# A change to a kernel

A Trainium2 kernel in Tile for eight cores. Each change is traced through the code before it is run; then its result is given, and at the end why.

## The inputs

From the reference program:

~~~python
kernel_name = 'mk_xattn_ffn_d1_seqx_r4_e438a9'
~~~

The reference program's inputs, by name, type and shape, before any split over the cores:

~~~text
x: bfloat16 [8, 512, 256]
ctx_1024: bfloat16 [8, 512, 256]
L0_xattn_Wq: bfloat16 [256, 256]
L0_xattn_bq: bfloat16 [256]
L0_xattn_Wk: bfloat16 [256, 256]
L0_xattn_bk: bfloat16 [256]
L0_xattn_Wv: bfloat16 [256, 256]
L0_xattn_bv: bfloat16 [256]
L0_xattn_gamma: bfloat16 [256]
L0_xattn_beta: bfloat16 [256]
L0_ffn_gate_w: bfloat16 [8, 256]
L0_ffn_expert_w: bfloat16 [8, 256, 256]
~~~

## The kernel

This version passes the check below.

~~~python
from concourse import mybir
BF = mybir.dt.bfloat16
F32 = mybir.dt.float32
I32 = mybir.dt.int32
ALU = mybir.AluOpType
AF = mybir.ActivationFunctionType
ET = mybir.EngineType
def input_shard_spec():
    sp = (("core_a", "core_b", "hbm"), None, None)
    return {"x": sp, "ctx_1024": sp}
def kernel(tc, ins, outs):
    nc = tc.nc
    with (
        tc.sbuf_pool(name="const", bufs=1) as cp,
        tc.sbuf_pool(name="work", bufs=2) as wp,
        tc.sbuf_pool(name="ptile", bufs=4) as pp,
        tc.psum_pool(name="spsum", bufs=2) as sp,
        tc.psum_pool(name="apsum", bufs=1) as ap_,
        tc.psum_pool(name="mpsum", bufs=3) as mp,
        tc.manual_schedule(engines={ET.Pool}),
    ):
        _body(tc, nc, ins, outs[0], cp, wp, pp, sp, ap_, mp)
def _body(tc, nc, ins, out, cp, wp, pp, sp, ap_, mp):
    x, ctx = ins["x"], ins["ctx_1024"]
    x_sb = cp.tile([128, 4, 256], BF, name="x_sb")
    ctxT = cp.tile([128, 2, 512], BF, name="ctxT")
    wk = cp.tile([128, 2, 256], BF, name="wk")
    wq = cp.tile([128, 2, 256], BF, name="wq")
    wkT = cp.tile([128, 2, 256], BF, name="wkT")
    wqT = cp.tile([128, 2, 256], BF, name="wqT")
    wvT = cp.tile([128, 2, 256], BF, name="wvT")
    weT = cp.tile([128, 2, 2048], BF, name="weT")
    rows = cp.tile([1, 3, 256], BF, name="rows")
    gb = cp.tile([128, 2, 256], BF, name="gb")
    gw = cp.tile([8, 256], BF, name="gw")
    xr = x[0].rearrange("(c p) f -> p c f", p=128)
    nc.sync.dma_start(out=x_sb[:, 0, :], in_=xr[:, 0, :])
    nc.scalar.dma_start(out=wk[:], in_=ins["L0_xattn_Wk"][:, :].rearrange("(b p) i -> p b i", p=128))
    nc.sync.dma_start_transpose(out=ctxT[:], in_=ctx[0])
    nc.scalar.dma_start(out=wq[:], in_=ins["L0_xattn_Wq"][:, :].rearrange("(b p) i -> p b i", p=128))
    nc.scalar.dma_start(out=x_sb[:, 1:4, :], in_=xr[:, 1:4, :])
    nc.sync.dma_start_transpose(out=wvT[:], in_=ins["L0_xattn_Wv"][:, :])
    nc.sync.dma_start_transpose(out=weT[:], in_=ins["L0_ffn_expert_w"][:, :, :].rearrange("e f h -> (e f) h"))
    onesm = cp.tile([128, 128], BF, name="onesm")
    ident = cp.tile([128, 128], BF, name="ident")
    negI = cp.tile([128, 128], BF, name="negI")
    mhalf = cp.tile([128, 1], F32, name="mhalf")
    iota8 = cp.tile([128, 8], F32, name="iota8")
    iotai = cp.tile([128, 9], I32, name="iotai")
    pbit = cp.tile([128, 1], I32, name="pbit")
    mask = cp.tile([128, 2], F32, name="mask")
    V = cp.tile([128, 4, 16, 32], BF, name="V")
    nc.vector.memset(onesm[:], 1.0)
    nc.gpsimd.affine_select(out=ident[:], in_=onesm[:], compare_op=ALU.is_equal, fill=0.0, base=0, pattern=[[-1, 128]], channel_multiplier=1)
    for i, n in enumerate(("L0_xattn_bk", "L0_xattn_bq", "L0_xattn_bv")):
        nc.gpsimd.dma_start(out=rows[:, i, :], in_=ins[n][:].unsqueeze(0))
    nc.gpsimd.iota(iotai[:, 0:8], [[1, 8]], base=0, channel_multiplier=0)
    nc.gpsimd.iota(iotai[:, 8:9], [[0, 1]], base=0, channel_multiplier=1)
    nc.vector.memset(mhalf[:], -0.5)
    nc.vector.tensor_scalar(out=pbit[:], in0=iotai[:, 8:9], scalar1=16, scalar2=None, op0=ALU.bitwise_and)
    nc.vector.tensor_scalar(out=mask[:, 1:2], in0=pbit[:], scalar1=1.0 / 16.0, scalar2=None, op0=ALU.mult)
    nc.vector.tensor_scalar(out=mask[:, 0:1], in0=pbit[:], scalar1=-1.0 / 16.0, scalar2=1.0, op0=ALU.mult, op1=ALU.add)
    nc.gpsimd.memset(V[:], 0.0)
    nc.gpsimd.memset(V[:, :, :, 16:17], 1.0)
    nc.gpsimd.dma_start(out=gw[:], in_=ins["L0_ffn_gate_w"][:, :])
    nc.gpsimd.dma_start(out=gb[:, 0, :], in_=ins["L0_xattn_gamma"][:].unsqueeze(0).to_broadcast([128, 256]))
    nc.gpsimd.dma_start(out=gb[:, 1, :], in_=ins["L0_xattn_beta"][:].unsqueeze(0).to_broadcast([128, 256]))
    xb = cp.tile([128, 4, 256], BF, name="xb")
    for c in range(4):
        nc.gpsimd.tensor_tensor(out=xb[:, c, :], in0=x_sb[:, c, :], in1=gb[:, 1, :], op=ALU.add)
    st1 = cp.tile([128, 4, 6], F32, name="st1")
    mv1 = cp.tile([128, 4, 2], F32, name="mv1")
    rs1 = cp.tile([128, 4], F32, name="rs1")
    xn = cp.tile([128, 4, 256], BF, name="xn")
    epsb = cp.tile([128, 1], F32, name="epsb")
    nc.vector.memset(epsb[:], 1e-5)
    nc.scalar.activation(out=mask[:, 0:1], in_=mask[:, 0:1], func=AF.Identity) if False else None
    def ln1(cs):
        lo, hi = cs[0], cs[-1] + 1
        for c in cs:
            nc.vector.bn_stats(st1[:, c, :], x_sb[:, c, :])
            nc.vector.bn_aggr(mv1[:, c, :], st1[:, c, :])
        nc.scalar.activation(out=rs1[:, lo:hi], in_=mv1[:, lo:hi, 1], func=AF.Ln, bias=epsb[:], scale=1.0)
        nc.scalar.activation(out=rs1[:, lo:hi], in_=rs1[:, lo:hi], func=AF.Exp, scale=-0.5)
        for c in cs:
            nc.vector.tensor_scalar(out=xn[:, c, :], in0=x_sb[:, c, :], scalar1=mv1[:, c, 0:1], scalar2=rs1[:, c : c + 1], op0=ALU.subtract, op1=ALU.mult)
    KT = cp.tile([128, 2, 512], BF, name="KT")
    QT = cp.tile([128, 2, 2, 512], BF, name="QT")
    xnT = cp.tile([128, 2, 512], BF, name="xnT")
    biasc = cp.tile([128, 4], F32, name="biasc")
    bqm = cp.tile([128, 2, 2], F32, name="bqm")
    gT = cp.tile([128, 2, 8], BF, name="gT")
    def wtr(dst, src, eng):
        ps = mp.tile([128, 2, 2, 128], BF, name="mT", tag="m")
        for kb in range(2):
            for b in range(2):
                nc.tensor.transpose(ps[:, kb, b, :], src[:, b, kb * 128 : (kb + 1) * 128], ident[:])
        if eng == "act":
            nc.scalar.activation(out=dst[:], in_=ps[:].rearrange("p k b o -> p k (b o)"), func=AF.Copy)
        else:
            nc.vector.tensor_copy(dst[:], ps[:].rearrange("p k b o -> p k (b o)"))
    def biases():
        bps = mp.tile([128, 512], F32, name="m")
        for i in range(2):
            for b in range(2):
                j = 2 * i + b
                nc.tensor.matmul(bps[:, j : j + 1], lhsT=rows[:, i, b * 128 : (b + 1) * 128], rhs=onesm[0:1, 0:1], start=True, stop=True, skip_group_check=True)
        nc.vector.tensor_copy(biasc[:], bps[:, 0:4])
        for b in range(2):
            nc.vector.tensor_scalar(out=bqm[:, b, :], in0=mask[:], scalar1=biasc[:, 2 + b : 3 + b], scalar2=None, op0=ALU.mult)
    def gates():
        gps = mp.tile([128, 512], F32, name="m")
        for b in range(2):
            nc.tensor.matmul(gps[:, b * 8 : b * 8 + 8], lhsT=gw[:, b * 128 : (b + 1) * 128], rhs=ident[0:8, 0:8], start=True, stop=True, skip_group_check=True)
        nc.vector.tensor_copy(gT[:], gps[:, 0:16].rearrange("p (b e) -> p b e", b=2))
        nc.vector.tensor_scalar(out=negI[:], in0=ident[:], scalar1=-1.0 / 256.0, scalar2=None, op0=ALU.mult)
    def kproj(b, k0, kn, eng):
        ps = mp.tile([128, 512], F32, name="m")
        for kb in range(2):
            nc.tensor.matmul(ps[:, 0:kn], lhsT=wkT[:, kb, b * 128 : (b + 1) * 128], rhs=ctxT[:, kb, k0 : k0 + kn], start=kb == 0, stop=kb == 1)
        if eng == "act":
            nc.scalar.activation(out=KT[:, b, k0 : k0 + kn], in_=ps[:, 0:kn], func=AF.Identity, bias=biasc[:, b : b + 1], scale=1.0)
        else:
            nc.vector.tensor_scalar(out=KT[:, b, k0 : k0 + kn], in0=ps[:, 0:kn], scalar1=biasc[:, b : b + 1], scalar2=None, op0=ALU.add)
    def xtr(cs):
        n = len(cs)
        ps = mp.tile([128, 2, 512], BF, name="mT2", tag="m")
        for i, c in enumerate(cs):
            for kb in range(2):
                nc.tensor.transpose(ps[:, kb, i * 128 : (i + 1) * 128], xn[:, c, kb * 128 : (kb + 1) * 128], ident[:])
        nc.vector.tensor_copy(xnT[:, :, cs[0] * 128 : (cs[-1] + 1) * 128], ps[:, :, 0 : n * 128])
    def qproj(b, q0, qn, eng0):
        ps = mp.tile([128, 512], F32, name="m")
        for kb in range(2):
            nc.tensor.matmul(ps[:, 0:qn], lhsT=wqT[:, kb, b * 128 : (b + 1) * 128], rhs=xnT[:, kb, q0 : q0 + qn], start=kb == 0, stop=kb == 1)
        for par in range(2):
            if eng0 == "act" and par == 0:
                nc.scalar.activation(out=QT[:, b, par, q0 : q0 + qn], in_=ps[:, 0:qn], func=AF.Identity, bias=bqm[:, b, par : par + 1], scale=mask[:, par : par + 1])
            else:
                nc.vector.tensor_scalar(out=QT[:, b, par, q0 : q0 + qn], in0=ps[:, 0:qn], scalar1=mask[:, par : par + 1], scalar2=bqm[:, b, par : par + 1], op0=ALU.mult, op1=ALU.add)
    def vproj(kc):
        ps = mp.tile([128, 512], F32, name="m")
        for kb in range(2):
            nc.tensor.matmul(ps[:, 0:256], lhsT=ctxT[:, kb, kc * 128 : (kc + 1) * 128], rhs=wvT[:, kb, :], start=kb == 0, stop=False)
        nc.tensor.matmul(ps[:, 0:256], lhsT=onesm[0:1, :], rhs=rows[:, 2, :], start=False, stop=True)
        nc.vector.tensor_copy(V[:, kc, :, 0:16], ps[:, 0:256].rearrange("p (h d) -> p h d", h=16))
    def qk_exp(c, kcs, q0, qn):
        b = c // 2
        S = sp.tile([128, 2, len(kcs), 2, qn], F32, name="S")
        for kk, kc in enumerate(kcs):
            for par in range(2):
                for gi in range(2):
                    g = 2 * (c % 2) + gi
                    nc.tensor.matmul(
                        S[:, gi, kk, par, :],
                        lhsT=KT[32 * g : 32 * g + 32, b, kc * 128 : (kc + 1) * 128],
                        rhs=QT[32 * g : 32 * g + 32, b, par, q0 : q0 + qn],
                        start=True, stop=True, skip_group_check=True,
                        tile_position=(32 * g, 0),
                    )
        P = pp.tile([128, 2, len(kcs), 2, qn], BF, name="P")
        nc.scalar.activation(out=P[:], in_=S[:], func=AF.Exp)
        return P
    def pv(acc, P, c, kcs, q0, qn):
        for kk, kc in enumerate(kcs):
            for hl in range(4):
                gi, par = hl // 2, hl % 2
                nc.tensor.matmul(acc[32 * hl : 32 * hl + 32, q0 : q0 + qn], lhsT=V[:, kc, 4 * c + hl, :], rhs=P[:, gi, kk, par, :], start=kc == 0, stop=kc == 3, tile_position=(0, 32 * hl), skip_group_check=True)
    def post(c, acc):
        zt = wp.tile([128, 16, 32], F32, name="zt")
        nc.vector.transpose(zt[:], acc[:].rearrange("p (r q) -> p q r", q=16))
        rec = wp.tile([128, 16], F32, name="rec")
        nc.vector.reciprocal(rec[:], zt[:, :, 16])
        z = wp.tile([128, 16, 16], BF, name="z")
        nc.vector.tensor_tensor(out=z[:], in0=zt[:, :, 0:16], in1=rec[:].unsqueeze(2).to_broadcast([128, 16, 16]), op=ALU.mult)
        y = wp.tile([128, 256], BF, name="y")
        nc.vector.tensor_tensor(out=y[:], in0=z[:].rearrange("p h d -> p (h d)"), in1=xn[:, c, :], op=ALU.add)
        s1 = wp.tile([128, 6], F32, name="s1")
        m1 = wp.tile([128, 2], F32, name="m1")
        r1 = wp.tile([128, 1], F32, name="r1")
        nc.vector.bn_stats(s1[:], y[:])
        nc.vector.bn_aggr(m1[:], s1[:])
        nc.vector.tensor_scalar_add(r1[:], m1[:, 1:2], 1e-5)
        nc.gpsimd.tensor_tensor(out=r1[:], in0=r1[:], in1=mhalf[:], op=ALU.pow)
        t = wp.tile([128, 256], F32, name="t")
        nc.vector.scalar_tensor_tensor(out=t[:], in0=y[:], scalar=m1[:, 0:1], in1=gb[:, 0, :], op0=ALU.subtract, op1=ALU.mult)
        x2 = wp.tile([128, 256], BF, name="x2")
        sm = wp.tile([128, 1], BF, name="sm")
        with nc.allow_low_precision(reason="row sum feeds a bf16 matmul operand"):
            nc.vector.scalar_tensor_tensor(out=x2[:], in0=t[:], scalar=r1[:], in1=xb[:, c, :], op0=ALU.mult, op1=ALU.add, accum_out=sm[:])
        ps = mp.tile([128, 512], F32, name="m")
        for kb in range(2):
            sl = ps[:, kb * 128 : (kb + 1) * 128]
            nc.tensor.matmul(sl, lhsT=x2[:, kb * 128 : (kb + 1) * 128], rhs=ident[:], start=True, stop=False, skip_group_check=True)
            nc.tensor.matmul(sl, lhsT=sm[:].to_broadcast([128, 128]), rhs=negI[:], start=False, stop=True, skip_group_check=True)
        x2T = wp.tile([128, 2, 128], BF, name="x2T")
        nc.vector.tensor_copy(x2T[:], ps[:, 0:256].rearrange("p (k q) -> p k q", k=2))
        gps = mp.tile([128, 512], F32, name="m")
        for kb in range(2):
            nc.tensor.matmul(gps[:, 0:8], lhsT=x2T[:, kb, :], rhs=gT[:, kb, :], start=kb == 0, stop=kb == 1)
        sc = wp.tile([128, 8], F32, name="sc")
        mx = wp.tile([128, 8], F32, name="mx")
        ix = wp.tile([128, 8], mybir.dt.uint32, name="ix")
        oh = wp.tile([128, 8], F32, name="oh")
        nc.vector.tensor_copy(sc[:], gps[:, 0:8])
        nc.vector.max(mx[:], sc[:])
        nc.vector.max_index(ix[:], mx[:], sc[:])
        nc.vector.tensor_scalar(out=oh[:], in0=iota8[:], scalar1=ix[:, 0:1], scalar2=None, op0=ALU.is_equal)
        s2 = wp.tile([128, 6], F32, name="s2")
        m2 = wp.tile([128, 2], F32, name="m2")
        r2 = wp.tile([128, 1], F32, name="r2")
        nc.vector.bn_stats(s2[:], x2[:])
        nc.vector.bn_aggr(m2[:], s2[:])
        nc.vector.tensor_scalar_add(r2[:], m2[:, 1:2], 1e-5)
        nc.gpsimd.tensor_tensor(out=r2[:], in0=r2[:], in1=mhalf[:], op=ALU.pow)
        sel = mp.tile([128, 512], F32, name="m")
        nc.tensor.matmul(sel[:, 0:256], lhsT=ident[:], rhs=x2[:], start=True, stop=False)
        for n in range(4):
            eps_ = mp.tile([128, 512], F32, name="m")
            for kb in range(2):
                nc.tensor.matmul(eps_[:], lhsT=x2T[:, kb, :], rhs=weT[:, kb, n * 512 : (n + 1) * 512], start=kb == 0, stop=kb == 1)
            tmp = wp.tile([128, 2, 256], BF, name="tmp")
            nc.vector.tensor_tensor(out=tmp[:], in0=eps_[:].rearrange("p (e f) -> p e f", e=2), in1=oh[:, 2 * n : 2 * n + 2].unsqueeze(2).to_broadcast([128, 2, 256]), op=ALU.mult)
            for i in range(2):
                nc.tensor.matmul(sel[:, 0:256], lhsT=ident[:], rhs=tmp[:, i, :], start=False, stop=(n == 3 and i == 1))
        mr = wp.tile([128, 1], F32, name="mr")
        xq = wp.tile([128, 256], BF, name="xq")
        nc.vector.tensor_tensor(out=mr[:], in0=m2[:, 0:1], in1=r2[:], op=ALU.mult)
        nc.vector.tensor_scalar(out=xq[:], in0=x2[:], scalar1=mr[:], scalar2=None, op0=ALU.subtract)
        o = wp.tile([128, 256], BF, name="o")
        nc.vector.scalar_tensor_tensor(out=o[:], in0=sel[:, 0:256], scalar=r2[:], in1=xq[:], op0=ALU.mult, op1=ALU.add)
        every = wp.tile([128, 8, 256], BF, name="every")
        with tc.collective(replica_groups=[list(range(8))], shared_outs=[every[:]], sems=1) as cc:
            (recv,) = cc.sems
            cc.remote_dma_broadcast_einops(every[:], o[:], remote_sem=recv, repeat="R p f -> S p R f")
            cc.wait_inc(recv, 16, acquire=[every[:]])
        nc.sync.dma_start(out=out[:, c * 128 : (c + 1) * 128, :].rearrange("r p f -> p r f"), in_=every[:])
    wtr(wkT, wk, "act")
    biases()
    ln1([0])
    wtr(wqT, wq, "act")
    kproj(0, 0, 256, "act")
    xtr([0])
    qproj(0, 0, 128, "act")
    ln1([1, 2, 3])
    tiles = [(0, (2 * kp, 2 * kp + 1), qq * 128, 128) for qq in range(4) for kp in range(2)]
    tiles += [(c, (kc,), qh * 256, 256) for c in range(1, 4) for qh in range(2) for kc in range(4)]
    accs = {}
    pend = []
    def drain_pv():
        P, (c, kcs, q0, qn) = pend.pop(0)
        if c not in accs:
            accs[c] = ap_.tile([128, 512], F32, name="acc")
        pv(accs[c], P, c, kcs, q0, qn)
        if kcs[-1] == 3 and q0 + qn == 512:
            post(c, accs[c])
    for n, (c, kcs, q0, qn) in enumerate(tiles):
        if n == 1:
            pass
        P = qk_exp(c, kcs, q0, qn)
        if n == 0:
            kproj(0, 256, 256, "dve")
            xtr([1, 2, 3])
            qproj(0, 128, 384, "dve")
            for kc in range(4):
                vproj(kc)
        if n == 3:
            iota8f = nc.vector.tensor_copy(iota8[:], iotai[:, 0:8])
            gates()
            kproj(1, 0, 512, "dve")
            qproj(1, 0, 512, "dve")
        pend.append((P, (c, kcs, q0, qn)))
        if len(pend) > 1:
            drain_pv()
    drain_pv()
~~~

## The check

Each version is built for the chip and then run in the instruction-level simulator with its race detector on. The run must end, and the outputs must be finite and agree with the reference within bounds. A version can fail by a data race, a semaphore race, a deadlock, NaN or inf, wrong values, a read of memory that it has not written, or a refusal by the build. The simulator fills memory that was never written with NaN and refuses most reads of bytes that still belong to an earlier tile. Tile gives a tile its slot at its first write; tiles of one tag take their slots in the order in which the code first writes them, while other ready work may be reordered; a deadlock over slots is found when the kernel is built. The race detector takes semaphore waits and drains, with what follows from them, as order. Queue order serves between TensorE's matmuls and transposes, except in the row-tile case below; on another engine it does not order a compute instruction's write after an earlier compute instruction's read, whatever the distance. It also counts as data races, when nothing orders them, two engines on one PSUM bank and 32-partition quadrant, reads included; two matmuls from different row tiles of one tiling mode into one bank and quadrant; and two Pool instructions in which different Q7 cores both read or both write the same 16 partitions, the cores being counted from each operand's start partition. A wait on an engine's compute instruction covers its earlier compute instructions. Most reads of SBUF or PSUM bytes last written under another tensor's name are refused, padding included.

## Change 1, to the kernel above

~~~diff
--- before.py
+++ after.py
@@ -2,9 +2,9 @@
 BF = mybir.dt.bfloat16
 F32 = mybir.dt.float32
 I32 = mybir.dt.int32
+U32 = mybir.dt.uint32
 ALU = mybir.AluOpType
 AF = mybir.ActivationFunctionType
-ET = mybir.EngineType
 def input_shard_spec():
     sp = (("core_a", "core_b", "hbm"), None, None)
     return {"x": sp, "ctx_1024": sp}
@@ -13,19 +13,18 @@
     with (
         tc.sbuf_pool(name="const", bufs=1) as cp,
         tc.sbuf_pool(name="work", bufs=2) as wp,
-        tc.sbuf_pool(name="ptile", bufs=4) as pp,
+        tc.sbuf_pool(name="ptile", bufs=8) as pp,
         tc.psum_pool(name="spsum", bufs=2) as sp,
         tc.psum_pool(name="apsum", bufs=1) as ap_,
-        tc.psum_pool(name="mpsum", bufs=3) as mp,
-        tc.manual_schedule(engines={ET.Pool}),
+        tc.psum_pool(name="xpsum", bufs=1) as xp,
+        tc.psum_pool(name="mpsum", bufs=2) as mp,
+        tc.manual_schedule(),
     ):
-        _body(tc, nc, ins, outs[0], cp, wp, pp, sp, ap_, mp)
-def _body(tc, nc, ins, out, cp, wp, pp, sp, ap_, mp):
+        _body(tc, nc, ins, outs[0], cp, wp, pp, sp, ap_, xp, mp)
+def _body(tc, nc, ins, out, cp, wp, pp, sp, ap_, xp, mp):
     x, ctx = ins["x"], ins["ctx_1024"]
     x_sb = cp.tile([128, 4, 256], BF, name="x_sb")
     ctxT = cp.tile([128, 2, 512], BF, name="ctxT")
-    wk = cp.tile([128, 2, 256], BF, name="wk")
-    wq = cp.tile([128, 2, 256], BF, name="wq")
     wkT = cp.tile([128, 2, 256], BF, name="wkT")
     wqT = cp.tile([128, 2, 256], BF, name="wqT")
     wvT = cp.tile([128, 2, 256], BF, name="wvT")
@@ -34,156 +33,169 @@
     gb = cp.tile([128, 2, 256], BF, name="gb")
     gw = cp.tile([8, 256], BF, name="gw")
     xr = x[0].rearrange("(c p) f -> p c f", p=128)
-    nc.sync.dma_start(out=x_sb[:, 0, :], in_=xr[:, 0, :])
-    nc.scalar.dma_start(out=wk[:], in_=ins["L0_xattn_Wk"][:, :].rearrange("(b p) i -> p b i", p=128))
+    nc.scalar.dma_start(out=x_sb[:, 0, :], in_=xr[:, 0, :])
     nc.sync.dma_start_transpose(out=ctxT[:], in_=ctx[0])
-    nc.scalar.dma_start(out=wq[:], in_=ins["L0_xattn_Wq"][:, :].rearrange("(b p) i -> p b i", p=128))
+    nc.scalar.dma_start_transpose(out=wkT[:], in_=ins["L0_xattn_Wk"][:, :])
+    nc.scalar.dma_start_transpose(out=wqT[:], in_=ins["L0_xattn_Wq"][:, :])
     nc.scalar.dma_start(out=x_sb[:, 1:4, :], in_=xr[:, 1:4, :])
     nc.sync.dma_start_transpose(out=wvT[:], in_=ins["L0_xattn_Wv"][:, :])
     nc.sync.dma_start_transpose(out=weT[:], in_=ins["L0_ffn_expert_w"][:, :, :].rearrange("e f h -> (e f) h"))
-    onesm = cp.tile([128, 128], BF, name="onesm")
+    onesm = cp.tile([128, 512], BF, name="onesm")
     ident = cp.tile([128, 128], BF, name="ident")
     negI = cp.tile([128, 128], BF, name="negI")
-    mhalf = cp.tile([128, 1], F32, name="mhalf")
     iota8 = cp.tile([128, 8], F32, name="iota8")
     iotai = cp.tile([128, 9], I32, name="iotai")
     pbit = cp.tile([128, 1], I32, name="pbit")
     mask = cp.tile([128, 2], F32, name="mask")
     V = cp.tile([128, 4, 16, 32], BF, name="V")
-    nc.vector.memset(onesm[:], 1.0)
-    nc.gpsimd.affine_select(out=ident[:], in_=onesm[:], compare_op=ALU.is_equal, fill=0.0, base=0, pattern=[[-1, 128]], channel_multiplier=1)
-    for i, n in enumerate(("L0_xattn_bk", "L0_xattn_bq", "L0_xattn_bv")):
-        nc.gpsimd.dma_start(out=rows[:, i, :], in_=ins[n][:].unsqueeze(0))
-    nc.gpsimd.iota(iotai[:, 0:8], [[1, 8]], base=0, channel_multiplier=0)
-    nc.gpsimd.iota(iotai[:, 8:9], [[0, 1]], base=0, channel_multiplier=1)
-    nc.vector.memset(mhalf[:], -0.5)
-    nc.vector.tensor_scalar(out=pbit[:], in0=iotai[:, 8:9], scalar1=16, scalar2=None, op0=ALU.bitwise_and)
-    nc.vector.tensor_scalar(out=mask[:, 1:2], in0=pbit[:], scalar1=1.0 / 16.0, scalar2=None, op0=ALU.mult)
-    nc.vector.tensor_scalar(out=mask[:, 0:1], in0=pbit[:], scalar1=-1.0 / 16.0, scalar2=1.0, op0=ALU.mult, op1=ALU.add)
-    nc.gpsimd.memset(V[:], 0.0)
-    nc.gpsimd.memset(V[:, :, :, 16:17], 1.0)
-    nc.gpsimd.dma_start(out=gw[:], in_=ins["L0_ffn_gate_w"][:, :])
-    nc.gpsimd.dma_start(out=gb[:, 0, :], in_=ins["L0_xattn_gamma"][:].unsqueeze(0).to_broadcast([128, 256]))
-    nc.gpsimd.dma_start(out=gb[:, 1, :], in_=ins["L0_xattn_beta"][:].unsqueeze(0).to_broadcast([128, 256]))
     xb = cp.tile([128, 4, 256], BF, name="xb")
-    for c in range(4):
-        nc.gpsimd.tensor_tensor(out=xb[:, c, :], in0=x_sb[:, c, :], in1=gb[:, 1, :], op=ALU.add)
     st1 = cp.tile([128, 4, 6], F32, name="st1")
     mv1 = cp.tile([128, 4, 2], F32, name="mv1")
     rs1 = cp.tile([128, 4], F32, name="rs1")
     xn = cp.tile([128, 4, 256], BF, name="xn")
-    epsb = cp.tile([128, 1], F32, name="epsb")
-    nc.vector.memset(epsb[:], 1e-5)
-    nc.scalar.activation(out=mask[:, 0:1], in_=mask[:, 0:1], func=AF.Identity) if False else None
-    def ln1(cs):
-        lo, hi = cs[0], cs[-1] + 1
-        for c in cs:
-            nc.vector.bn_stats(st1[:, c, :], x_sb[:, c, :])
-            nc.vector.bn_aggr(mv1[:, c, :], st1[:, c, :])
-        nc.scalar.activation(out=rs1[:, lo:hi], in_=mv1[:, lo:hi, 1], func=AF.Ln, bias=epsb[:], scale=1.0)
-        nc.scalar.activation(out=rs1[:, lo:hi], in_=rs1[:, lo:hi], func=AF.Exp, scale=-0.5)
-        for c in cs:
-            nc.vector.tensor_scalar(out=xn[:, c, :], in0=x_sb[:, c, :], scalar1=mv1[:, c, 0:1], scalar2=rs1[:, c : c + 1], op0=ALU.subtract, op1=ALU.mult)
     KT = cp.tile([128, 2, 512], BF, name="KT")
     QT = cp.tile([128, 2, 2, 512], BF, name="QT")
     xnT = cp.tile([128, 2, 512], BF, name="xnT")
-    biasc = cp.tile([128, 4], F32, name="biasc")
-    bqm = cp.tile([128, 2, 2], F32, name="bqm")
     gT = cp.tile([128, 2, 8], BF, name="gT")
-    def wtr(dst, src, eng):
-        ps = mp.tile([128, 2, 2, 128], BF, name="mT", tag="m")
-        for kb in range(2):
-            for b in range(2):
-                nc.tensor.transpose(ps[:, kb, b, :], src[:, b, kb * 128 : (kb + 1) * 128], ident[:])
-        if eng == "act":
-            nc.scalar.activation(out=dst[:], in_=ps[:].rearrange("p k b o -> p k (b o)"), func=AF.Copy)
-        else:
-            nc.vector.tensor_copy(dst[:], ps[:].rearrange("p k b o -> p k (b o)"))
-    def biases():
-        bps = mp.tile([128, 512], F32, name="m")
-        for i in range(2):
-            for b in range(2):
-                j = 2 * i + b
-                nc.tensor.matmul(bps[:, j : j + 1], lhsT=rows[:, i, b * 128 : (b + 1) * 128], rhs=onesm[0:1, 0:1], start=True, stop=True, skip_group_check=True)
-        nc.vector.tensor_copy(biasc[:], bps[:, 0:4])
-        for b in range(2):
-            nc.vector.tensor_scalar(out=bqm[:, b, :], in0=mask[:], scalar1=biasc[:, 2 + b : 3 + b], scalar2=None, op0=ALU.mult)
+    warm = cp.tile([1, 1], F32, name="warm")
+    mhalf = cp.tile([128, 4], F32, name="mhalf")
+    nc.vector.memset(onesm[:], 1.0)
+    nc.vector.memset(mhalf[:], -0.5)
+    nc.scalar.activation(out=warm[:], in_=onesm[0:1, 0:1], func=AF.Exp)
+    for i, n in enumerate(("L0_xattn_bk", "L0_xattn_bq")):
+        nc.gpsimd.dma_start(out=rows[:, i, :], in_=ins[n][:].unsqueeze(0))
+    nc.gpsimd.affine_select(out=ident[:], in_=onesm[:, 0:128], compare_op=ALU.is_equal, fill=0.0, base=0, pattern=[[-1, 128]], channel_multiplier=1)
+    nc.gpsimd.iota(iotai[:, 8:9], [[0, 1]], base=0, channel_multiplier=1)
+    nc.gpsimd.iota(iotai[:, 0:8], [[1, 8]], base=0, channel_multiplier=0)
+    nc.vector.memset(V[:].rearrange("p a b c -> p (a b c)").bitcast(U32), 0)
+    nc.vector.memset(V[:, :, :, 16:17], 1.0)
+    nc.vector.tensor_scalar(out=pbit[:], in0=iotai[:, 8:9], scalar1=16, scalar2=None, op0=ALU.bitwise_and)
+    nc.vector.tensor_copy(iota8[:], iotai[:, 0:8])
+    nc.vector.tensor_scalar(out=mask[:, 1:2], in0=pbit[:], scalar1=1.0 / 16.0, scalar2=None, op0=ALU.mult)
+    nc.vector.tensor_scalar(out=mask[:, 0:1], in0=pbit[:], scalar1=-1.0 / 16.0, scalar2=1.0, op0=ALU.mult, op1=ALU.add)
+    nc.vector.tensor_scalar(out=negI[:], in0=ident[:], scalar1=-1.0 / 256.0, scalar2=None, op0=ALU.mult)
+    def rstd(dst, var):
+        nc.vector.tensor_scalar_add(dst, var, 1e-5)
+        nc.gpsimd.tensor_tensor(out=dst, in0=dst, in1=mhalf[:, 0 : dst.shape[1]], op=ALU.pow)
+    def ln1a(cs):
+        for c in cs:
+            nc.vector.bn_stats(st1[:, c, :], x_sb[:, c, :])
+        for c in cs:
+            nc.vector.bn_aggr(mv1[:, c, :], st1[:, c, :])
+        lo, hi = cs[0], cs[-1] + 1
+        rstd(rs1[:, lo:hi], mv1[:, lo:hi, 1])
+    def ln1b(c):
+        nc.vector.tensor_scalar(out=xn[:, c, :], in0=x_sb[:, c, :], scalar1=mv1[:, c, 0:1], scalar2=rs1[:, c : c + 1], op0=ALU.subtract, op1=ALU.mult)
+    def dummy(k, n=512):
+        ps = sp.tile([128, 1024], F32, name="S")
+        for _ in range(k):
+            nc.tensor.matmul(ps[:, 0:n], lhsT=onesm[:, 0:128], rhs=onesm[:, 0:n], start=True, stop=True, skip_group_check=True)
     def gates():
         gps = mp.tile([128, 512], F32, name="m")
         for b in range(2):
             nc.tensor.matmul(gps[:, b * 8 : b * 8 + 8], lhsT=gw[:, b * 128 : (b + 1) * 128], rhs=ident[0:8, 0:8], start=True, stop=True, skip_group_check=True)
         nc.vector.tensor_copy(gT[:], gps[:, 0:16].rearrange("p (b e) -> p b e", b=2))
-        nc.vector.tensor_scalar(out=negI[:], in0=ident[:], scalar1=-1.0 / 256.0, scalar2=None, op0=ALU.mult)
-    def kproj(b, k0, kn, eng):
-        ps = mp.tile([128, 512], F32, name="m")
-        for kb in range(2):
-            nc.tensor.matmul(ps[:, 0:kn], lhsT=wkT[:, kb, b * 128 : (b + 1) * 128], rhs=ctxT[:, kb, k0 : k0 + kn], start=kb == 0, stop=kb == 1)
+    def proj_bias(ps, i, b, n):
+        nc.tensor.matmul(ps[:, 0:n], lhsT=rows[:, i, b * 128 : (b + 1) * 128], rhs=onesm[0:1, 0:n], start=True, stop=False)
+    def kproj(ps, b, k0, kn, eng):
+        for kb in range(2):
+            nc.tensor.matmul(ps[:, 0:kn], lhsT=wkT[:, kb, b * 128 : (b + 1) * 128], rhs=ctxT[:, kb, k0 : k0 + kn], start=False, stop=kb == 1)
         if eng == "act":
-            nc.scalar.activation(out=KT[:, b, k0 : k0 + kn], in_=ps[:, 0:kn], func=AF.Identity, bias=biasc[:, b : b + 1], scale=1.0)
+            nc.scalar.activation(out=KT[:, b, k0 : k0 + kn], in_=ps[:, 0:kn], func=AF.Copy)
         else:
-            nc.vector.tensor_scalar(out=KT[:, b, k0 : k0 + kn], in0=ps[:, 0:kn], scalar1=biasc[:, b : b + 1], scalar2=None, op0=ALU.add)
-    def xtr(cs):
-        n = len(cs)
-        ps = mp.tile([128, 2, 512], BF, name="mT2", tag="m")
-        for i, c in enumerate(cs):
-            for kb in range(2):
-                nc.tensor.transpose(ps[:, kb, i * 128 : (i + 1) * 128], xn[:, c, kb * 128 : (kb + 1) * 128], ident[:])
-        nc.vector.tensor_copy(xnT[:, :, cs[0] * 128 : (cs[-1] + 1) * 128], ps[:, :, 0 : n * 128])
-    def qproj(b, q0, qn, eng0):
-        ps = mp.tile([128, 512], F32, name="m")
-        for kb in range(2):
-            nc.tensor.matmul(ps[:, 0:qn], lhsT=wqT[:, kb, b * 128 : (b + 1) * 128], rhs=xnT[:, kb, q0 : q0 + qn], start=kb == 0, stop=kb == 1)
+            nc.vector.tensor_copy(KT[:, b, k0 : k0 + kn], ps[:, 0:kn])
+    def xtr(pool, c):
+        ps = pool.tile([128, 2, 128], BF, name="mT2", tag="m" if pool is mp else "x")
+        for kb in range(2):
+            nc.tensor.transpose(ps[:, kb, :], xn[:, c, kb * 128 : (kb + 1) * 128], ident[:])
+        nc.vector.tensor_copy(xnT[:, :, c * 128 : (c + 1) * 128], ps[:])
+    def qproj(ps, b, q0, qn, eng="dve"):
+        for kb in range(2):
+            nc.tensor.matmul(ps[:, 0:qn], lhsT=wqT[:, kb, b * 128 : (b + 1) * 128], rhs=xnT[:, kb, q0 : q0 + qn], start=False, stop=kb == 1)
         for par in range(2):
-            if eng0 == "act" and par == 0:
-                nc.scalar.activation(out=QT[:, b, par, q0 : q0 + qn], in_=ps[:, 0:qn], func=AF.Identity, bias=bqm[:, b, par : par + 1], scale=mask[:, par : par + 1])
+            if eng == "both" and par == 0:
+                nc.scalar.activation(out=QT[:, b, par, q0 : q0 + qn], in_=ps[:, 0:qn], func=AF.Copy, scale=mask[:, par : par + 1])
             else:
-                nc.vector.tensor_scalar(out=QT[:, b, par, q0 : q0 + qn], in0=ps[:, 0:qn], scalar1=mask[:, par : par + 1], scalar2=bqm[:, b, par : par + 1], op0=ALU.mult, op1=ALU.add)
+                nc.vector.tensor_scalar(out=QT[:, b, par, q0 : q0 + qn], in0=ps[:, 0:qn], scalar1=mask[:, par : par + 1], scalar2=None, op0=ALU.mult)
     def vproj(kc):
         ps = mp.tile([128, 512], F32, name="m")
         for kb in range(2):
             nc.tensor.matmul(ps[:, 0:256], lhsT=ctxT[:, kb, kc * 128 : (kc + 1) * 128], rhs=wvT[:, kb, :], start=kb == 0, stop=False)
-        nc.tensor.matmul(ps[:, 0:256], lhsT=onesm[0:1, :], rhs=rows[:, 2, :], start=False, stop=True)
+        nc.tensor.matmul(ps[:, 0:256], lhsT=onesm[0:1, 0:128], rhs=rows[:, 2, :], start=False, stop=True)
         nc.vector.tensor_copy(V[:, kc, :, 0:16], ps[:, 0:256].rearrange("p (h d) -> p h d", h=16))
-    def qk_exp(c, kcs, q0, qn):
+    tiles = [(0, (2 * kp, 2 * kp + 1), qq) for qq in range(4) for kp in range(2)]
+    tiles += [(c, (kc,), qh) for c in range(1, 4) for qh in range(2) for kc in range(4)]
+    def rhs_cols(t, src):
+        c, kcs, qq = t
+        if c == 0:
+            return src[:, qq * 128 : (qq + 1) * 128]
+        return src.rearrange("p (r q) -> p q r", q=16)[:, 8 * qq : 8 * qq + 8, :]
+    def qk(t):
+        c, kcs, qq = t
         b = c // 2
-        S = sp.tile([128, 2, len(kcs), 2, qn], F32, name="S")
+        S = sp.tile([128, 1024], F32, name="S")
+        w = 512 // len(kcs) // 2
         for kk, kc in enumerate(kcs):
             for par in range(2):
                 for gi in range(2):
                     g = 2 * (c % 2) + gi
+                    o = gi * 512 + (kk * 2 + par) * w
+                    dst = S[:, o : o + w]
+                    if c:
+                        dst = dst.rearrange("p (q r) -> p q r", r=32)
                     nc.tensor.matmul(
-                        S[:, gi, kk, par, :],
+                        dst,
                         lhsT=KT[32 * g : 32 * g + 32, b, kc * 128 : (kc + 1) * 128],
-                        rhs=QT[32 * g : 32 * g + 32, b, par, q0 : q0 + qn],
+                        rhs=rhs_cols(t, QT[32 * g : 32 * g + 32, b, par, :]),
                         start=True, stop=True, skip_group_check=True,
                         tile_position=(32 * g, 0),
                     )
-        P = pp.tile([128, 2, len(kcs), 2, qn], BF, name="P")
+        return S
+    def ex(S):
+        P = pp.tile([128, 1024], BF, name="P")
         nc.scalar.activation(out=P[:], in_=S[:], func=AF.Exp)
         return P
-    def pv(acc, P, c, kcs, q0, qn):
+    def pv(acc, P, t):
+        c, kcs, qq = t
+        w = 512 // len(kcs) // 2
         for kk, kc in enumerate(kcs):
             for hl in range(4):
                 gi, par = hl // 2, hl % 2
-                nc.tensor.matmul(acc[32 * hl : 32 * hl + 32, q0 : q0 + qn], lhsT=V[:, kc, 4 * c + hl, :], rhs=P[:, gi, kk, par, :], start=kc == 0, stop=kc == 3, tile_position=(0, 32 * hl), skip_group_check=True)
-    def post(c, acc):
-        zt = wp.tile([128, 16, 32], F32, name="zt")
-        nc.vector.transpose(zt[:], acc[:].rearrange("p (r q) -> p q r", q=16))
-        rec = wp.tile([128, 16], F32, name="rec")
-        nc.vector.reciprocal(rec[:], zt[:, :, 16])
-        z = wp.tile([128, 16, 16], BF, name="z")
-        nc.vector.tensor_tensor(out=z[:], in0=zt[:, :, 0:16], in1=rec[:].unsqueeze(2).to_broadcast([128, 16, 16]), op=ALU.mult)
-        y = wp.tile([128, 256], BF, name="y")
-        nc.vector.tensor_tensor(out=y[:], in0=z[:].rearrange("p h d -> p (h d)"), in1=xn[:, c, :], op=ALU.add)
-        s1 = wp.tile([128, 6], F32, name="s1")
+                o = gi * 512 + (kk * 2 + par) * w
+                nc.tensor.matmul(acc[32 * hl : 32 * hl + 32, qq * w : (qq + 1) * w], lhsT=V[:, kc, 4 * c + hl, :], rhs=P[:, o : o + w], start=kc == 0, stop=kc == 3, tile_position=(0, 32 * hl), skip_group_check=True)
+    ctxs = {}
+    def zpart(c, acc, h):
+        if c not in ctxs:
+            ctxs[c] = dict(
+                zt=wp.tile([128, 16, 32], F32, name="zt"),
+                rec=wp.tile([128, 16], F32, name="rec"),
+                y=wp.tile([128, 256], BF, name="y"),
+                s1=wp.tile([128, 12], F32, name="s1"),
+            )
+        d = ctxs[c]
+        zt, rec, y, s1 = d["zt"], d["rec"], d["y"], d["s1"]
+        q = slice(8 * h, 8 * h + 8)
+        f = slice(128 * h, 128 * h + 128)
+        if c == 0:
+            if h == 0:
+                nc.vector.transpose(zt[:], acc[:].rearrange("p (r q) -> p q r", q=16))
+        else:
+            nc.vector.transpose(zt[:, q, :], acc[:, 256 * h : 256 * h + 256].rearrange("p (q r) -> p q r", r=32))
+        nc.vector.reciprocal(rec[:, q], zt[:, q, 16])
+        nc.vector.tensor_tensor(out=zt[:, q, 0:16], in0=zt[:, q, 0:16], in1=rec[:, q].unsqueeze(2).to_broadcast([128, 8, 16]), op=ALU.mult)
+        nc.vector.tensor_tensor(out=y[:, f].rearrange("p (q d) -> p q d", d=16), in0=zt[:, q, 0:16], in1=xn[:, c, f].rearrange("p (q d) -> p q d", d=16), op=ALU.add)
+        nc.vector.bn_stats(s1[:, 6 * h : 6 * h + 6], y[:, f])
+    def post(c):
+        last = c == 3
+        d = ctxs[c]
+        y, s1 = d["y"], d["s1"]
         m1 = wp.tile([128, 2], F32, name="m1")
         r1 = wp.tile([128, 1], F32, name="r1")
-        nc.vector.bn_stats(s1[:], y[:])
         nc.vector.bn_aggr(m1[:], s1[:])
-        nc.vector.tensor_scalar_add(r1[:], m1[:, 1:2], 1e-5)
-        nc.gpsimd.tensor_tensor(out=r1[:], in0=r1[:], in1=mhalf[:], op=ALU.pow)
+        rstd(r1[:], m1[:, 1:2])
         t = wp.tile([128, 256], F32, name="t")
         nc.vector.scalar_tensor_tensor(out=t[:], in0=y[:], scalar=m1[:, 0:1], in1=gb[:, 0, :], op0=ALU.subtract, op1=ALU.mult)
+        yield
         x2 = wp.tile([128, 256], BF, name="x2")
         sm = wp.tile([128, 1], BF, name="sm")
         with nc.allow_low_precision(reason="row sum feeds a bf16 matmul operand"):
@@ -193,40 +205,64 @@
             sl = ps[:, kb * 128 : (kb + 1) * 128]
             nc.tensor.matmul(sl, lhsT=x2[:, kb * 128 : (kb + 1) * 128], rhs=ident[:], start=True, stop=False, skip_group_check=True)
             nc.tensor.matmul(sl, lhsT=sm[:].to_broadcast([128, 128]), rhs=negI[:], start=False, stop=True, skip_group_check=True)
+        if not last:
+            yield
         x2T = wp.tile([128, 2, 128], BF, name="x2T")
         nc.vector.tensor_copy(x2T[:], ps[:, 0:256].rearrange("p (k q) -> p k q", k=2))
         gps = mp.tile([128, 512], F32, name="m")
         for kb in range(2):
             nc.tensor.matmul(gps[:, 0:8], lhsT=x2T[:, kb, :], rhs=gT[:, kb, :], start=kb == 0, stop=kb == 1)
+        s2 = wp.tile([128, 6], F32, name="s2")
+        m2 = wp.tile([128, 2], F32, name="m2")
+        r2 = wp.tile([128, 1], F32, name="r2")
+        nc.vector.bn_stats(s2[:], x2[:])
+        nc.vector.bn_aggr(m2[:], s2[:])
+        rstd(r2[:], m2[:, 1:2])
+        if not last:
+            yield
         sc = wp.tile([128, 8], F32, name="sc")
         mx = wp.tile([128, 8], F32, name="mx")
-        ix = wp.tile([128, 8], mybir.dt.uint32, name="ix")
+        ix = wp.tile([128, 8], U32, name="ix")
         oh = wp.tile([128, 8], F32, name="oh")
         nc.vector.tensor_copy(sc[:], gps[:, 0:8])
         nc.vector.max(mx[:], sc[:])
         nc.vector.max_index(ix[:], mx[:], sc[:])
         nc.vector.tensor_scalar(out=oh[:], in0=iota8[:], scalar1=ix[:, 0:1], scalar2=None, op0=ALU.is_equal)
-        s2 = wp.tile([128, 6], F32, name="s2")
-        m2 = wp.tile([128, 2], F32, name="m2")
-        r2 = wp.tile([128, 1], F32, name="r2")
-        nc.vector.bn_stats(s2[:], x2[:])
-        nc.vector.bn_aggr(m2[:], s2[:])
-        nc.vector.tensor_scalar_add(r2[:], m2[:, 1:2], 1e-5)
-        nc.gpsimd.tensor_tensor(out=r2[:], in0=r2[:], in1=mhalf[:], op=ALU.pow)
-        sel = mp.tile([128, 512], F32, name="m")
+        sel = xp.tile([128, 512], F32, name="x")
         nc.tensor.matmul(sel[:, 0:256], lhsT=ident[:], rhs=x2[:], start=True, stop=False)
+        accq = []
+        def accumulate(stop):
+            tmp = accq.pop(0)
+            for i in range(2):
+                nc.tensor.matmul(sel[:, 0:256], lhsT=ident[:], rhs=tmp[:, i, :], start=False, stop=stop and i == 1)
         for n in range(4):
-            eps_ = mp.tile([128, 512], F32, name="m")
+            if last:
+                big = sp.tile([128, 1024], F32, name="S") if n % 2 == 0 else big
+                eps_ = big[:, (n % 2) * 512 : (n % 2) * 512 + 512]
+            else:
+                eps_ = mp.tile([128, 512], F32, name="m")[:]
             for kb in range(2):
-                nc.tensor.matmul(eps_[:], lhsT=x2T[:, kb, :], rhs=weT[:, kb, n * 512 : (n + 1) * 512], start=kb == 0, stop=kb == 1)
-            tmp = wp.tile([128, 2, 256], BF, name="tmp")
-            nc.vector.tensor_tensor(out=tmp[:], in0=eps_[:].rearrange("p (e f) -> p e f", e=2), in1=oh[:, 2 * n : 2 * n + 2].unsqueeze(2).to_broadcast([128, 2, 256]), op=ALU.mult)
-            for i in range(2):
-                nc.tensor.matmul(sel[:, 0:256], lhsT=ident[:], rhs=tmp[:, i, :], start=False, stop=(n == 3 and i == 1))
+                nc.tensor.matmul(eps_, lhsT=x2T[:, kb, :], rhs=weT[:, kb, n * 512 : (n + 1) * 512], start=kb == 0, stop=kb == 1)
+            tmp = wp.tile([128, 2, 256], BF, name="tmp%d" % n)
+            if last and n % 2 == 1:
+                for i in range(2):
+                    e = 2 * n + i
+                    nc.scalar.activation(out=tmp[:, i, :], in_=eps_[:, i * 256 : (i + 1) * 256], func=AF.Copy, scale=oh[:, e : e + 1])
+            else:
+                nc.vector.tensor_tensor(out=tmp[:], in0=eps_.rearrange("p (e f) -> p e f", e=2), in1=oh[:, 2 * n : 2 * n + 2].unsqueeze(2).to_broadcast([128, 2, 256]), op=ALU.mult)
+            accq.append(tmp)
+            if not last:
+                if n > 0:
+                    accumulate(False)
+                yield
+        while accq:
+            accumulate(len(accq) == 1)
         mr = wp.tile([128, 1], F32, name="mr")
         xq = wp.tile([128, 256], BF, name="xq")
         nc.vector.tensor_tensor(out=mr[:], in0=m2[:, 0:1], in1=r2[:], op=ALU.mult)
         nc.vector.tensor_scalar(out=xq[:], in0=x2[:], scalar1=mr[:], scalar2=None, op0=ALU.subtract)
+        if not last:
+            yield
         o = wp.tile([128, 256], BF, name="o")
         nc.vector.scalar_tensor_tensor(out=o[:], in0=sel[:, 0:256], scalar=r2[:], in1=xq[:], op0=ALU.mult, op1=ALU.add)
         every = wp.tile([128, 8, 256], BF, name="every")
@@ -235,41 +271,88 @@
             cc.remote_dma_broadcast_einops(every[:], o[:], remote_sem=recv, repeat="R p f -> S p R f")
             cc.wait_inc(recv, 16, acquire=[every[:]])
         nc.sync.dma_start(out=out[:, c * 128 : (c + 1) * 128, :].rearrange("r p f -> p r f"), in_=every[:])
-    wtr(wkT, wk, "act")
-    biases()
-    ln1([0])
-    wtr(wqT, wq, "act")
-    kproj(0, 0, 256, "act")
-    xtr([0])
-    qproj(0, 0, 128, "act")
-    ln1([1, 2, 3])
-    tiles = [(0, (2 * kp, 2 * kp + 1), qq * 128, 128) for qq in range(4) for kp in range(2)]
-    tiles += [(c, (kc,), qh * 256, 256) for c in range(1, 4) for qh in range(2) for kc in range(4)]
+    dummy(8)
+    ln1a([0])
+    kps = mp.tile([128, 512], F32, name="m")
+    proj_bias(kps, 0, 0, 256)
+    qps = mp.tile([128, 512], F32, name="m")
+    proj_bias(qps, 1, 0, 128)
+    ln1b(0)
+    xtr(xp, 0)
+    kproj(kps, 0, 0, 256, "act")
+    qproj(qps, 0, 0, 128, "both")
+    nc.gpsimd.dma_start(out=rows[:, 2, :], in_=ins["L0_xattn_bv"][:].unsqueeze(0))
+    S = [qk(tiles[0])]
+    kps = mp.tile([128, 512], F32, name="m")
+    proj_bias(kps, 0, 0, 256)
+    kproj(kps, 0, 256, 256, "dve")
+    ln1a([1, 2, 3])
+    S.append(qk(tiles[1]))
+    nc.gpsimd.dma_start(out=gb[:, 0, :], in_=ins["L0_xattn_gamma"][:].unsqueeze(0).to_broadcast([128, 256]))
+    nc.gpsimd.dma_start(out=gb[:, 1, :], in_=ins["L0_xattn_beta"][:].unsqueeze(0).to_broadcast([128, 256]))
+    nc.gpsimd.dma_start(out=gw[:], in_=ins["L0_ffn_gate_w"][:, :])
+    def early():
+        for c in range(1, 4):
+            ln1b(c)
+            xtr(xp, c)
+            ps = mp.tile([128, 512], F32, name="m")
+            proj_bias(ps, 1, 0, 128)
+            qproj(ps, 0, c * 128, 128)
+            vproj(c - 1)
+            yield
+        vproj(3)
+        yield
+        for c in range(4):
+            nc.gpsimd.tensor_tensor(out=xb[:, c, :], in0=x_sb[:, c, :], in1=gb[:, 1, :], op=ALU.add)
+        gates()
+        ps = mp.tile([128, 512], F32, name="m")
+        proj_bias(ps, 0, 1, 512)
+        kproj(ps, 1, 0, 512, "dve")
+        yield
+        ps = mp.tile([128, 512], F32, name="m")
+        proj_bias(ps, 1, 1, 512)
+        qproj(ps, 1, 0, 512)
+    fillers = [early()]
+    def step():
+        for g in list(fillers):
+            try:
+                next(g)
+                break
+            except StopIteration:
+                fillers.remove(g)
     accs = {}
     pend = []
     def drain_pv():
-        P, (c, kcs, q0, qn) = pend.pop(0)
+        P, t = pend.pop(0)
+        c, kcs, qq = t
         if c not in accs:
             accs[c] = ap_.tile([128, 512], F32, name="acc")
-        pv(accs[c], P, c, kcs, q0, qn)
-        if kcs[-1] == 3 and q0 + qn == 512:
-            post(c, accs[c])
-    for n, (c, kcs, q0, qn) in enumerate(tiles):
-        if n == 1:
+        pv(accs[c], P, t)
+        if kcs[-1] == 3:
+            if c == 0 and qq == 3:
+                zpart(c, accs[c], 0)
+                zpart(c, accs[c], 1)
+                fillers.append(post(c))
+            elif c > 0:
+                zpart(c, accs[c], qq)
+                if qq == 1:
+                    fillers.append(post(c))
+    N = len(tiles)
+    for n in range(N):
+        P = ex(S[n])
+        if n + 2 < N:
+            S.append(qk(tiles[n + 2]))
+        if n >= 5 or n == N - 1:
+            while pend and (len(pend) > 1 or n == N - 1):
+                drain_pv()
+                if n < N - 1 and n > 8:
+                    break
+                if n < N - 1 and len(pend) <= max(1, 8 - n):
+                    break
+        pend.append((P, tiles[n]))
+        step()
+    while pend:
+        drain_pv()
+    for g in fillers:
+        for _ in g:
             pass
-        P = qk_exp(c, kcs, q0, qn)
-        if n == 0:
-            kproj(0, 256, 256, "dve")
-            xtr([1, 2, 3])
-            qproj(0, 128, 384, "dve")
-            for kc in range(4):
-                vproj(kc)
-        if n == 3:
-            iota8f = nc.vector.tensor_copy(iota8[:], iotai[:, 0:8])
-            gates()
-            kproj(1, 0, 512, "dve")
-            qproj(1, 0, 512, "dve")
-        pend.append((P, (c, kcs, q0, qn)))
-        if len(pend) > 1:
-            drain_pv()
-    drain_pv()
~~~

### Trace

1. The hunks in order.
 - Header: drops `ET`, adds `U32`; pools become ptile 8, spsum 2, apsum 1, xpsum 1, mpsum 2; `tc.manual_schedule()` names no engine.
 - Loads: `wk`/`wq` and their PE transposes go; `wkT`, `wqT` come by `dma_start_transpose` on the scalar queue.
 - Setup: `onesm` widens to 512 columns, `mhalf` to 4; `warm` is added; V is zeroed through a U32 view; `rows[:, 2]`, `gb`, `gw` load later.
 - LN1: split into `ln1a`/`ln1b`, with the reciprocal root done by `rstd` on Pool.
 - Projections: biases enter PSUM through `proj_bias`, a K=1 matmul; `kproj`/`qproj` continue with `start=False`. `xtr` takes one chunk at a time.
 - Attention: S and P become flat [128, 1024]; for c > 0, query columns are permuted by `rhs_cols`.
 - Post: split into `zpart` and a generator `post`; `sel` moves to tag "x"; the last chunk borrows "S" tiles.
 - Driver: `early()` is a generator advanced by `step()`; qk runs two tiles ahead.

2. PSUM room. An "S" tile is 1024 × 4 = 4096 bytes, two banks, and two slots take four. apsum takes one, xpsum one, mpsum two: 4 + 1 + 1 + 2 = 8 banks, which is what the Trainium skill's PSUM page gives per partition. It fits exactly.

3. Transposes on two queues. `ctxT`, `wvT`, `weT` go from sync; `wkT`, `wqT` from scalar. The DMA page of the Trainium skill says transposes in flight from two streams corrupt each other unless the later waits for the earlier. Tile serializes transposing DMAs on different streams, so these are ordered. The destination layout [128, 2, 256] is the one `wvT` already uses for a [256, 256] source: closed.

4. Projection banks. `proj_bias` issues `start=True` over columns 0:n and `kproj` follows with `start=False` in that bank. For `kps`, n=256 and kn=256; for `qps`, 128 and 128; for the later ones 512 and 512. The columns agree, and `kps` and `qps` are separate tiles, hence separate banks. Does the second group clear the first's bits? No, because a clear stays in its own bank.

5. Slot order in the prologue. `dummy(8)` writes the first S slot and nothing reads it, so it releases after its matmuls. `qk(tiles[0])` takes the other slot, and `qk(tiles[1])` takes the dummy's. In the loop, `ex(S[n])` is traced before `qk(tiles[n + 2])`, so the slot's reader precedes its next writer. Tag "m": `kps`, `qps`, then a new `kps` after the first one's evacuation. No cycle appears.

6. P slots. No drain occurs for n = 0..4, so five P tiles wait; at n=5 a sixth is written and the drain goes 5, 4, 3 and stops on `len(pend) <= max(1, 8 - n)`. Six is below eight.

7. Post slots. In `post`, `ps` takes "m" and its reader follows at most one yield later. `step()` breaks after the first filler that advances, and early() ends at n=5, before `post(0)` is added. `gps` and the next `eps_` use two slots with `sc` traced between them. No later writer stands before an earlier reader on the printed path.

8. Row tiles in qk. With `gi` 0 and 1 the destinations start at column 0 and 512, two different banks, while `par` and `kk` stay within the same row tile. Two row tiles therefore never share a bank within a tile, and between tiles the `ex` read orders them. Closed.

9. Now the reads of QT. Is every column written before the qk that uses it? The list is `for qq in range(4) for kp in range(2)`:
 - tiles[0] = (0, (0, 1), 0)
 - tiles[1] = (0, (2, 3), 0)
 - tiles[2] = (0, (0, 1), 1)
 - tiles[3] = (0, (2, 3), 1)
 - tiles[4] = (0, (0, 1), 2)

 For c = 0, `rhs_cols` returns `src[:, qq * 128 : (qq + 1) * 128]`.

10. The prologue writes QT only by `qproj(qps, 0, 0, 128, "both")`, so b=0, both par, columns 0:128. tiles[0] and tiles[1] read those columns: good. KT columns 0:256 and 256:512 are both written before their first readers.

11. Trip n=0: `P = ex(S[0])`, then `if n + 2 < N: S.append(qk(tiles[n + 2]))`, which traces tiles[2]. Its rhs is `QT[32 * g : 32 * g + 32, 0, par, 128:256]`. Who has written those columns? Only `qproj(ps, 0, c * 128, 128)` with c=1 inside `early()`. A generator runs nothing until `next`, and the sole `next` during the loop is in `step()`, the last line of the trip. Before trip 0 there is no call to `step()`. The matmuls of tiles[2] are therefore traced before the write.

12. Could scheduling rescue it? Dependencies follow traced order: a read traced first gives a write-after-read edge, so the qproj evacuation comes after the matmuls. Nothing else fills QT; it has no memset and lies in a bufs=1 pool under its own name. The matmuls read bytes never written.

13. Later trips. n=1 asks for tiles[3], columns 128:256, written by step 0. n=2 asks for tiles[4], columns 256:384, written at step 1. n=4 asks for tiles[6], columns 384:512, written at step 2. n=14 asks for tiles[16], c=2, b=1, written by step 5. Only tiles[2] is early, by one trip.

14. Remaining places. `iota8`, `mask`, `negI` are written in setup; `gb`, `gw`, `rows[:, 2]` are loaded ahead of their readers. `xb` is written at step 4, before `post(0)`. `zpart` writes both halves of `s1` and `y` before `post` reads them.

15. Weighing. The slot and bank checks close. The read of QT columns 128:256 at trip 0 is certain on every schedule and comes early. Its NaN would also flow through S, `ex` and the softmax into chunk 0, so a NaN report is the nearest alternative; the cause is the unwritten read, which should be met first.

Verdict before the run: it reads memory that it has not written, or goes out of bounds (chance of passing: 4 in 100).

### Result

The version read memory that it had not written, or went out of bounds.

~~~text
concourse.bass_interp.WorkerFailure: Worker process crashed during simulation: 1 (exit code 1), 2 (exit code 1), 3 (exit code 1), 4 (exit code 1), 5 (exit code 1), 6 (exit code 1), 7 (exit code 1), 8 (exit code 1)
Worker 1 raised RuntimeError: Attempt to read data for sbuf tensor QT_147 (id: 29) accessed memory that's uninitialized
(The other workers' errors are in this exception's `raised`, and on stderr.)
~~~

## Trying a fix

Steps 11 and 12 found it: `QT_147` in the message is the tile `QT`, of which `qk(tiles[2])` in trip 0 reads columns 128:256 before the first `next` on `early()` writes them. The repair here advances that generator once before the loop; this also keeps every later chunk a trip ahead.

~~~diff
--- before.py
+++ after.py
@@ -339,4 +339,5 @@
                     fillers.append(post(c))
     N = len(tiles)
+    step()
     for n in range(N):
         P = ex(S[n])
~~~

The added call writes QT columns 128:256 before trip 0; chunks 2 and 3 follow in trips 0 and 1, before the reads in trips 2 and 4. It needs only tags "m" and "x", whose earlier tiles have been evacuated, and `early()` still ends before `post(0)` is added. The six waiting P tiles and eight banks are unchanged. The remaining risk is a fault in the rewritten posts or column permutation that the early stop hid. Chance of passing: 84 in 100.

The patched version passed the check.

The run confirms that one advance of `early()` before the loop ends the refusal and that no second fault shows in the check; the patched version was not run on a chip. The patch cures the fault by moving the write ahead of its reader. What it gives up is placement: chunk 1's projections and `vproj(0)` now stand before `ex(S[0])` in program order.

## Why change 1 failed

The deciding rule, that a version can fail by a read of memory that it has not written, comes from the check. Before the change, `qk_exp` was traced in its own trip, and trip 0 called `qproj(0, 128, 384, "dve")` before trip 2 asked for the first of those columns. The lookahead of two took that protection away.

The code settles the chip: tiles[2] would multiply leftover SBUF bytes, giving wrong scores for queries 128 to 255 against keys 0 to 255 in the heads of c=0.

The trace in hindsight. Steps 9 to 12 decided it, and the result confirms them. Step 13's later trips recount correctly: tiles[3], [4], [6] and [16] are each written before their read.

Step 7 holds where it says "early() ends at n=5, before `post(0)` is added". In the failing version `early()` has five yields, used at n=0..4, and its tail runs in the `step()` of n=5, where `next` raises StopIteration. The drains of trips 5 to 8 take tiles[0] to tiles[6], and `drain_pv` in trip n=9 takes tiles[7] and appends `post(0)`. In the patched version the tail runs at n=4, with the drains unchanged.

One clause of step 4 is false: "for the later ones 512 and 512" fits only the two b=1 groups. The second `kps` group uses 256 and 256, and the three `qproj` groups in `early()` for c=1 to 3 use 128 and 128. Their columns agree as well, so step 4's conclusion stands.

Step 3 rests on Tile's serializing of transposes; the passing run fits that but proves nothing about the chip.

To carry over. When work moves into a generator and a consumer is traced ahead by a lookahead of two, list for each lookahead tile the columns it reads and check that the `next` writing them is called earlier in program order.
